# Edge phase on the Pool engine: the upper split of the loaded features folded into the end-sum stage, with the stage tables and waits adjusted to match

A Trainium2 kernel in raw Bass, reviewed for correctness before it was run.

## The reference

~~~python
import numpy as np
import jax
import jax.numpy as jnp
def _softmax(x, axis=-1):
    return jax.nn.softmax(x, axis=axis)
def _gelu(x):
    return jax.nn.gelu(x, approximate=True)
def _silu(x):
    return jax.nn.silu(x)
def _sigmoid(x):
    return jax.nn.sigmoid(x)
def _layernorm(x, axis=-1, eps=1e-05):
    m = jnp.mean(x, axis=axis, keepdims=True)
    v = jnp.var(x, axis=axis, keepdims=True)
    return (x - m) / jnp.sqrt(v + eps)
def _scatter_add(tgt, idx, src, axis=0):
    return tgt.at[idx].add(src)
def _segment_sum(src, seg, n):
    return jax.ops.segment_sum(src, seg, n)
kernel_name = 'mk_adj_resnorm_d4_adj_r2_e7beaf'
def setup_inputs(seed: int=0):
    np.random.seed(seed)
    _w = jnp.asarray
    def _rec_inputs():
        import jax
        import jax.numpy as jnp
        _gk = jax.random.key(seed)
        x = -0.0005207 + 1.001 * jax.random.normal(jax.random.fold_in(_gk, 1), (64, 128, 128), jnp.float32)
        _a = jax.random.bernoulli(jax.random.fold_in(_gk, 2), 0.015625, (64, 128, 128))
        _a = jnp.logical_or(_a, jnp.swapaxes(_a, -1, -2))
        _a = jnp.logical_or(_a, jnp.eye(128, dtype=bool))
        _af = _a.astype(jnp.float32)
        adj = _af
        _nm = jnp.ones((64, 128), dtype=bool)
        nodemask = _nm
        return (x, adj, nodemask)
    x, adj, nodemask = _rec_inputs()
    def _L0_gnn_setup():
        import jax, jax.numpy as jnp
        import numpy as np
        B, N, F, H = (16, 512, 128, 128)
        key = jax.random.key(seed)
        k1, k2, k3, k4, k5 = jax.random.split(key, 5)
        x = jax.random.normal(k1, (B, N, F), dtype=jnp.float32)
        adjacency = (jax.random.uniform(k2, (B, N, N)) < 0.05).astype(jnp.float32)
        node_mask = jax.random.uniform(k3, (B, N)) < 0.9
        W1 = jax.random.normal(k4, (F, H), dtype=jnp.float32) / np.sqrt(F)
        b1 = jnp.zeros((H,), dtype=jnp.float32)
        W2 = jax.random.normal(k5, (H, F), dtype=jnp.float32) / np.sqrt(H)
        b2 = jnp.zeros((F,), dtype=jnp.float32)
        eps = jnp.zeros((1,), dtype=jnp.float32)
        return {'x': x, 'adjacency': adjacency, 'node_mask': node_mask, 'W1': W1, 'b1': b1, 'W2': W2, 'b2': b2, 'eps': eps}
    _L0_gnn_all = _L0_gnn_setup()
    _L0_gnn_in = {k: v for k, v in _L0_gnn_all.items() if k in ('W1', 'b1', 'W2', 'b2', 'eps')}
    del _L0_gnn_all
    def _L1_gnn_setup():
        import jax, jax.numpy as jnp
        import numpy as np
        key = jax.random.key(seed)
        k1, k2, k3, k4 = jax.random.split(key, 4)
        B, N, D = (8, 1024, 128)
        embeddings = jax.random.normal(k1, (B, N, D), dtype=jnp.float32)
        adjacency_matrix = jax.random.uniform(k2, (B, N, N), dtype=jnp.float32)
        cost_matrix = jax.random.uniform(k3, (B, N, N), dtype=jnp.float32)
        W = jax.random.normal(k4, (D, 2 * D), dtype=jnp.float32) * (1.0 / np.sqrt(2 * D))
        b = jnp.zeros((D,), dtype=jnp.float32)
        return {'embeddings': embeddings, 'adjacency_matrix': adjacency_matrix, 'cost_matrix': cost_matrix, 'W': W, 'b': b}
    _L1_gnn_all = _L1_gnn_setup()
    _L1_gnn_in = {k: v for k, v in _L1_gnn_all.items() if k in ('W', 'b')}
    del _L1_gnn_all
    def _L2_gnn_setup():
        import jax, jax.numpy as jnp
        import numpy as np
        def _normalize_adjacency(adj):
            N = adj.shape[-1]
            adj_self = adj + jnp.eye(N, dtype=adj.dtype)
            rowsum = adj_self.sum(axis=2)
            d_inv_sqrt = rowsum ** (-0.5)
            d_inv_sqrt = jnp.where(jnp.isinf(d_inv_sqrt), 0.0, d_inv_sqrt)
            return adj_self * d_inv_sqrt[:, :, None] * d_inv_sqrt[:, None, :]
        key = jax.random.key(seed)
        k1, k2, k3 = jax.random.split(key, 3)
        B, N, Fin, Fout = (32, 512, 128, 128)
        x = jax.random.normal(k1, (B, N, Fin), dtype=jnp.float32)
        adj = jax.random.uniform(k2, (B, N, N), dtype=jnp.float32)
        limit = float(np.sqrt(6.0 / (Fin + Fout)))
        weight = jax.random.uniform(k3, (Fin, Fout), dtype=jnp.float32, minval=-limit, maxval=limit)
        bias = jnp.zeros((Fout,), dtype=jnp.float32)
        return {'x': x, 'adj': adj, 'weight': weight, 'bias': bias}
    _L2_gnn_all = _L2_gnn_setup()
    _L2_gnn_in = {k: v for k, v in _L2_gnn_all.items() if k in ('weight', 'bias')}
    del _L2_gnn_all
    def _L3_gnn_setup():
        import jax, jax.numpy as jnp
        import numpy as np
        B, S, H, HID = (1, 512, 128, 128)
        LN_EPS = 1e-05
        def _layernorm(y, gamma, beta):
            mu = jnp.mean(y, axis=-1, keepdims=True)
            var = jnp.mean(jnp.square(y - mu), axis=-1, keepdims=True)
            return (y - mu) * jax.lax.rsqrt(var + LN_EPS) * gamma + beta
        key = jax.random.key(seed)
        ks = jax.random.split(key, 8)
        x = jax.random.normal(ks[0], (B, S, H), dtype=jnp.float32)
        adj = jax.random.uniform(ks[1], (B, S, S), dtype=jnp.float32)
        W1 = jax.random.normal(ks[2], (2 * H, HID), dtype=jnp.float32) / np.sqrt(2 * H)
        b1 = jnp.zeros((HID,), dtype=jnp.float32)
        W2 = jax.random.normal(ks[3], (HID, HID), dtype=jnp.float32) / np.sqrt(HID)
        b2 = jnp.zeros((HID,), dtype=jnp.float32)
        gamma = jnp.ones((HID,), dtype=jnp.float32)
        beta = jnp.zeros((HID,), dtype=jnp.float32)
        return {'x': x, 'adj': adj, 'W1': W1, 'b1': b1, 'W2': W2, 'b2': b2, 'gamma': gamma, 'beta': beta}
    _L3_gnn_all = _L3_gnn_setup()
    _L3_gnn_in = {k: v for k, v in _L3_gnn_all.items() if k in ('W1', 'b1', 'W2', 'b2', 'gamma', 'beta')}
    del _L3_gnn_all
    return {'x': x, 'adj': adj, 'nodemask': nodemask, 'L0_gnn_W1': _L0_gnn_in['W1'], 'L0_gnn_b1': _L0_gnn_in['b1'], 'L0_gnn_W2': _L0_gnn_in['W2'], 'L0_gnn_b2': _L0_gnn_in['b2'], 'L0_gnn_eps': _L0_gnn_in['eps'], 'L1_gnn_W': _L1_gnn_in['W'], 'L1_gnn_b': _L1_gnn_in['b'], 'L2_gnn_weight': _L2_gnn_in['weight'], 'L2_gnn_bias': _L2_gnn_in['bias'], 'L3_gnn_W1': _L3_gnn_in['W1'], 'L3_gnn_b1': _L3_gnn_in['b1'], 'L3_gnn_W2': _L3_gnn_in['W2'], 'L3_gnn_b2': _L3_gnn_in['b2'], 'L3_gnn_gamma': _L3_gnn_in['gamma'], 'L3_gnn_beta': _L3_gnn_in['beta']}
def reference(x, adj, nodemask, L0_gnn_W1, L0_gnn_b1, L0_gnn_W2, L0_gnn_b2, L0_gnn_eps, L1_gnn_W, L1_gnn_b, L2_gnn_weight, L2_gnn_bias, L3_gnn_W1, L3_gnn_b1, L3_gnn_W2, L3_gnn_b2, L3_gnn_gamma, L3_gnn_beta):
    import jax
    import jax.numpy as jnp
    def _L0_gnn_ref(x, adjacency, node_mask, W1, b1, W2, b2, eps):
        import jax, jax.numpy as jnp
        import numpy as np
        B, N, F, H = (16, 512, 128, 128)
        x_agg = jnp.einsum('bnf,bnm->bmf', x, adjacency)
        h = (1.0 + eps) * x + x_agg
        y = jnp.maximum(h @ W1 + b1, 0.0) @ W2 + b2
        return jnp.where(node_mask[..., None], y, jnp.zeros((), dtype=y.dtype))
    def _L1_gnn_ref(embeddings, adjacency_matrix, cost_matrix, W, b):
        import jax, jax.numpy as jnp
        import numpy as np
        degree = adjacency_matrix.sum(axis=-1)[:, :, None]
        sum_neighbors = jnp.einsum('bid,bij->bjd', embeddings, cost_matrix) / degree
        concatenated = jnp.concatenate([embeddings, sum_neighbors], axis=-1)
        out = jnp.einsum('bnk,dk->bnd', concatenated, W) + b
        return jax.nn.relu(out)
    def _L2_gnn_ref(x, adj, weight, bias):
        import jax, jax.numpy as jnp
        import numpy as np
        def _normalize_adjacency(adj):
            N = adj.shape[-1]
            adj_self = adj + jnp.eye(N, dtype=adj.dtype)
            rowsum = adj_self.sum(axis=2)
            d_inv_sqrt = rowsum ** (-0.5)
            d_inv_sqrt = jnp.where(jnp.isinf(d_inv_sqrt), 0.0, d_inv_sqrt)
            return adj_self * d_inv_sqrt[:, :, None] * d_inv_sqrt[:, None, :]
        adj_norm = _normalize_adjacency(adj)
        support = jnp.einsum('bni,io->bno', x, weight)
        out = jnp.einsum('bnm,bmo->bno', adj_norm, support) + bias
        return out
    def _L3_gnn_ref(x, adj, W1, b1, W2, b2, gamma, beta):
        import jax, jax.numpy as jnp
        import numpy as np
        B, S, H, HID = (1, 512, 128, 128)
        LN_EPS = 1e-05
        def _layernorm(y, gamma, beta):
            mu = jnp.mean(y, axis=-1, keepdims=True)
            var = jnp.mean(jnp.square(y - mu), axis=-1, keepdims=True)
            return (y - mu) * jax.lax.rsqrt(var + LN_EPS) * gamma + beta
        hi = jnp.einsum('bsh,hk->bsk', x, W1[:H])
        hj = jnp.einsum('bsh,hk->bsk', x, W1[H:])
        h = jax.nn.relu(hi[:, :, None, :] + hj[:, None, :, :] + b1)
        y = jnp.einsum('bijk,kl->bijl', h, W2) + b2
        y = _layernorm(y, gamma, beta)
        out = jnp.einsum('bij,bijh->bih', adj, y)
        return out
    x = _layernorm(x + _L0_gnn_ref(x, adj, nodemask, L0_gnn_W1, L0_gnn_b1, L0_gnn_W2, L0_gnn_b2, L0_gnn_eps), axis=-1)
    x = _layernorm(x + _L1_gnn_ref(x, adj, adj, L1_gnn_W, L1_gnn_b), axis=-1)
    x = _layernorm(x + _L2_gnn_ref(x, adj, L2_gnn_weight, L2_gnn_bias), axis=-1)
    x = _layernorm(x + _L3_gnn_ref(x, adj, L3_gnn_W1, L3_gnn_b1, L3_gnn_W2, L3_gnn_b2, L3_gnn_gamma, L3_gnn_beta), axis=-1)
    return x
_drawn_inputs = setup_inputs
def setup_inputs(seed=0):
    import zlib
    import numpy as np
    out = dict(_drawn_inputs(seed))
    spreads = {'L0_gnn_b1': (0.0, 0.1),
     'L0_gnn_b2': (0.0, 0.1),
     'L1_gnn_b': (0.0, 0.1),
     'L2_gnn_bias': (0.0, 0.1),
     'L3_gnn_b1': (0.0, 0.1),
     'L3_gnn_b2': (0.0, 0.1),
     'L3_gnn_gamma': (1.0, 0.2),
     'L3_gnn_beta': (0.0, 0.1)}
    factors = {}
    for name, (base, spread) in spreads.items():
        noise = np.random.default_rng([zlib.crc32(name.encode()), seed]).standard_normal(out[name].shape)
        drawn = base * np.exp(spread * noise) if base else spread * noise
        out[name] = jnp.asarray(drawn.astype(out[name].dtype))
    for name, factor in factors.items():
        out[name] = (out[name] * factor).astype(out[name].dtype)
    return out
~~~

## The kernel before

This version passed the check below.

Parts that the change does not touch are left out, as marked.

~~~python
import concourse.bass as bass
from concourse import mybir
from contextlib import ExitStack
from functools import partial
P = 128
B = 64
GROUP = 2
GROUPS = B // GROUP
SLOTS = 4
ROUNDS = GROUPS // SLOTS
PERIOD = 24.2
APART = PERIOD / SLOTS
AGES1 = 4
UNITS = GROUPS
PERIOD3 = 16.6
GW = GROUP * P
ELL = 4
CSR = 2
SLOT_W = ELL * P
CSR_W = CSR * P
CAPACITY = CSR_W
CH = 384
TILES = CH // P
ALL_CHUNKS = -(-P * P // CH)
LN_EPS = 1e-5
FRONT = ["L0_W1", "L0_W2", "L0_b2"]
BACK = ["L1_WaT", "L1_WbT", "L2_W", "L3_W1a", "L3_W1b", "L3_W2", "L1_b", "L2_b", "L3_b2", "gamma", "beta"]
COLS = ["L0_b1", "L3_b1"]
FRONT_W = len(FRONT) * P + len(COLS)
BACK_W = len(BACK) * P
def gnn_stack(nc, x_d, a_d, at_d, mask_d, diag_d, front_d, back_d, eps_d, a_g, at_g, out_d):
# ... lines 32 to 34 left out
    ALU = mybir.AluOpType
    ACT = mybir.ActivationFunctionType
    AX = mybir.AxisListType
    hh_s = nc.dram_tensor("hh_scratch", (GROUPS, P, GROUP * 2 * P), f32).ap()
    res_s = nc.dram_tensor("res_scratch", (GROUPS, P, GW), f32).ap()
    ot_s = nc.dram_tensor("ot_scratch", (GROUPS, P, GW), bf16).ap()
    ctx = ExitStack()
    with ctx:
        def sb(name, shape, dt=f32):
            return ctx.enter_context(nc.sbuf_tensor(name, shape, dt))
        def sem(name):
            return ctx.enter_context(nc.semaphore(name))
        front = sb("front", [P, FRONT_W])
        back = sb("back", [P, BACK_W])
        C = {n: front[:, i * P:(i + 1) * P] for i, n in enumerate(FRONT)}
# ... lines 50 to 91 left out
        X, AT = slots("X"), slots("AT")
        A = slots("A")
        A0 = slots("A0_")
        AD = slots("AD")
# ... lines 96 to 127 left out
        gOT = [sb(f"gOT{q}", [P, GROUP, P], bf16) for q in K2]
        gH = [sb(f"gH{q}", [P, GROUP, 2 * P]) for q in K2]
        gHu = [sb(f"gHu{q}", [P, GROUP, 2 * P], f32r) for q in K2]
        gHl = [sb(f"gHl{q}", [P, GROUP, 2 * P], f32r) for q in K2]
        gRES = [sb(f"gRES{q}", [P, GROUP, P]) for q in K2]
        TE = [sb(f"TE{q}", [P, GROUP, ELL - 1, P], f32r) for q in K2]
        hs = [sb(f"hs{q}", [P, GROUP, P]) for q in K2]
        Qp = [sb(f"Qp{q}", [P, GROUP, P], f32r) for q in K2]
        begun = [sb(f"begun{q}", [P, GROUP, CSR_W], bf16) for q in K2]
        S = [sb(f"S{q}", [P, GROUP, CSR_W], f32r) for q in K2]
        T = [sb(f"T{q}", [P, GROUP, CSR_W], f32r) for q in K2]
        ST = [sb(f"ST{q}", [P, GROUP * CSR, P]) for q in K2]
# ... lines 140 to 165 left out
        bank = [ctx.enter_context(nc.psum_tensor(f"bank{n}", [P, 512], f32)) for n in range(8)]
# ... lines 167 to 178 left out
        COUNTS = GROUP * (P + 1)
# ... lines 180 to 205 left out
        aS, aT, abegun = run(S[0][:, :, :])[:, 0:CH], run(T[0][:, :, :])[:, 0:CH], run(begun[0][:, :, :])[:, 0:CH]
        aHu, aHl, apos = gHu[0][:, 0, :], gHl[0][:, 0, :], Qp[0][:, 0, :]
        aST, asq = ST[0][:, 0:TILES, :], sqE[0][:, 0:TILES, :]
        aWS, ayn, ahT = ym[0][:, 0, 0:TILES, :], yC[0][:, 0:TILES, :], hE[0][:, 0:CH]
# ... lines 210 to 222 left out
        s_v = sem("vector_setup_steps")
        s_scaled = sem("scaled_identity_ready")
        s_bias = sem("biases_split")
        s_tables = sem("edge_tables_ready")
# ... lines 227 to 246 left out
        got_loaded = [sem(f"got_loaded{q}") for q in K2]
        gh_loaded = [sem(f"gh_loaded{q}") for q in K2]
        gres_loaded = [sem(f"gres_loaded{q}") for q in K2]
        names3 = ["QT_psum", "TE_ready", "Qp_ready", "begun_ready", "S_psum", "S_ready", "V_psum", "T_ready", "ST_psum", "ST_ready",
                  "split_up", "split_done", "hs_ready", "HE0_psum", "HE1_psum", "HC_psum", "hE0_ready", "hE1_ready", "hC_ready",
                  "YE0_psum", "YE1_psum", "YC_psum", "sqE0_ready", "sqE1_ready", "sqC_ready", "ssE0_ready", "ssE1_ready", "ssC_ready",
                  "esd_ready", "erstd_ready", "wE_ready", "ymE0_ready", "ymE1_ready", "yC_ready", "O_psum", "half_done", "accE_ready",
# ... lines 254 to 256 left out
        last_ready, s_ones = sem("last_ready"), sem("ones_set")
        anames = ["A_loaded", "nz_done", "counted", "cnt_ready", "off_psum", "off_ready", "in_loaded", "res_loaded", "split_up", "split_done",
                  "at_high", "at_rest", "at_middle", "at_split", "rank_done", "shifted", "pos_ready", "begun_ready", "S_psum", "S_ready",
                  "ST_psum", "ST_ready", "V_psum", "T_ready", "T16_ready", "H_psum", "hT_ready", "M_psum", "WS_ready", "Y_psum", "sq_ready",
# ... lines 261 to 266 left out
        SLOT_STORED = ROUNDS * 2 * 16 + 1
# ... lines 268 to 276 left out
        def is_last(r):
            return isinstance(r, int) and r == ROUNDS - 1
        def rounds(engine, stages, once=(), counted=()):
            def all_counts(r):
                return [count(r - age) for age in range(AGES1)]
            plan = [(at, 0, i, 0, stage) for i, (at, stage) in enumerate(once)]
            for i, (at, stage) in enumerate(stages):
                for k in K4:
                    for r in range(AGES1 - int((at + APART * k) // PERIOD)):
                        plan.append((PERIOD * r + at + APART * k, 1, i, k, partial(stage, k, r, SLOTS * r + k + 1)))
            for _, _, _, _, call in sorted(plan, key=lambda x: x[:4]):
                call()
            with engine.Fori(AGES1, ROUNDS - 1) as r:
                counts = [[engine.snap(n) for n in ns] for ns in all_counts(r)]
                for age in counted:
                    for n in counts[age]:
                        engine.wait_ge(x_loaded[0], n)
                staggered(stages, r, counts, range(AGES1))
        def wait_past(engine, semaphore, n):
            if not isinstance(n, int) or n > 0:
                engine.wait_ge(semaphore, n)
        T3 = {"idx": 0, "T": 2.44, "spu": 3.82, "hs": 6.51, "beg": 7.08, "Qp": 7.27, "rows": 8.02, "spl": 8.21, "kS": 11.23, "V": 11.89,
              "g0": 12.34, "T2": 14.04, "r0": 14.78, "cols": 15.16, "gc": 15.34, "kST": 15.55, "g1": 15.81, "rc": 16.63, "r1": 17.9,
              "m0": 18.3, "mc": 19.24, "s0": 19.26, "m1": 19.31, "sqc": 20.27, "d0": 20.97, "s1": 21.21, "dc": 21.5, "d1": 23.51,
              "std": 23.58, "rec": 24.31, "w": 25.33, "x0": 25.58, "yn": 25.84, "x1": 25.92, "a1": 28.54, "a2": 29.78, "sc": 31.11,
              "tot": 33.56, "gm": 33.91, "rs": 34.76, "st": 35.78, "ag": 37.68, "fstd": 38.76, "frec": 41.49, "om": 43.47, "sh": 46.57,
              "app": 49.01, "sd0": 17.4, "sd1": 18.41}
        AGES = 4
        START3, EARLY, CATCH = 216.0, 5.0, 25.0
        FIRST = {("hs", 0): 193.88, ("hs", 1): 203.06, ("hs", 2): 228.54, ("hs", 3): 232.05, ("hs", 4): 243.91, ("hs", 5): 262.58,
                 ("idx", 0): 203.62, ("idx", 1): 219.35, ("idx", 2): 223.78, ("idx", 3): 227.16, ("idx", 4): 230.38, ("idx", 5): 242.5,
                 ("spu", 0): 204.68, ("spu", 1): 216.74, ("spu", 2): 227.57, ("spu", 3): 231.12, ("spu", 4): 240.12, ("spu", 5): 250.79,
                 ("T", 0): 210.51, ("T", 1): 220.72, ("T", 2): 225.29, ("T", 3): 228.29, ("T", 4): 238.75, ("T", 5): 252.6, ("spl", 0): 212.12,
                 ("spl", 1): 219.62, ("spl", 2): 228.58, ("spl", 3): 231.17, ("spl", 4): 246.81, ("spl", 5): 256.05, ("g0", 0): 213.17,
                 ("g0", 1): 222.01, ("g0", 2): 229.77, ("g0", 3): 240.37, ("g0", 4): 248.35, ("g0", 5): 264.13, ("r0", 0): 214.49, ("r0", 1): 222.78,
                 ("r0", 2): 235.17, ("r0", 3): 242.65, ("r0", 4): 257.85, ("r0", 5): 270.16, ("g1", 0): 215.48, ("g1", 1): 226.63, ("g1", 2): 236.52,
                 ("g1", 3): 246.3, ("g1", 4): 259.38, ("g1", 5): 273.33, ("m0", 0): 215.75, ("m0", 1): 231.91, ("m0", 2): 242.27, ("m0", 3): 253.78,
                 ("m0", 4): 268.91, ("m0", 5): 278.72, ("s0", 0): 217.68, ("s0", 1): 233.03, ("s0", 2): 242.5, ("s0", 3): 258.48, ("s0", 4): 269.81,
                 ("s0", 5): 279.23, ("r1", 0): 217.79, ("r1", 1): 226.99, ("r1", 2): 237.19, ("r1", 3): 247.9, ("r1", 4): 262.35, ("r1", 5): 275.23,
                 ("m1", 0): 218.74, ("m1", 1): 233.75, ("m1", 2): 242.41, ("m1", 3): 251.79, ("m1", 4): 270, ("m1", 5): 278.55, ("Qp", 0): 219.19,
                 ("Qp", 1): 222.1, ("Qp", 2): 226.42, ("Qp", 3): 229.35, ("Qp", 4): 239.8, ("Qp", 5): 257.03, ("beg", 0): 219.53, ("beg", 1): 224.39,
                 ("beg", 2): 225.69, ("beg", 3): 240.58, ("beg", 4): 244.47, ("beg", 5): 247.21, ("rows", 0): 219.62, ("rows", 1): 225.56,
                 ("rows", 2): 229.73, ("rows", 3): 243.06, ("rows", 4): 251.45, ("rows", 5): 263.45, ("s1", 0): 220.31, ("s1", 1): 234.83,
                 ("s1", 2): 243.22, ("s1", 3): 256.11, ("s1", 4): 271.57, ("s1", 5): 278.98, ("kS", 0): 220.61, ("kS", 1): 226.47, ("kS", 2): 229.8,
                 ("kS", 3): 243.33, ("kS", 4): 251.52, ("kS", 5): 265.07, ("d1", 0): 220.83, ("d1", 1): 235.59, ("d1", 2): 244.18, ("d1", 3): 256.72,
                 ("d1", 4): 273.08, ("d1", 5): 279.86, ("V", 0): 221.2, ("V", 1): 226.86, ("V", 2): 230.81, ("V", 3): 244.4, ("V", 4): 257.29,
                 ("V", 5): 270.11, ("T2", 0): 222.36, ("T2", 1): 227.11, ("T2", 2): 234.25, ("T2", 3): 245.11, ("T2", 4): 257.73, ("T2", 5): 272.9,
                 ("cols", 0): 223.8, ("cols", 1): 228.19, ("cols", 2): 236.96, ("cols", 3): 246.55, ("cols", 4): 261.85, ("cols", 5): 272.97,
                 ("gc", 0): 224.76, ("gc", 1): 229.1, ("gc", 2): 238.28, ("gc", 3): 247.38, ("gc", 4): 261.99, ("gc", 5): 274.28, ("kST", 0): 225.01,
                 ("kST", 1): 228.65, ("kST", 2): 242.85, ("kST", 3): 249.8, ("kST", 4): 262.68, ("kST", 5): 273.1, ("rc", 0): 226.69,
                 ("rc", 1): 230.61, ("rc", 2): 239.96, ("rc", 3): 252.32, ("rc", 4): 268.18, ("rc", 5): 278.49, ("d0", 0): 226.81, ("d0", 1): 233.03,
                 ("d0", 2): 243.62, ("d0", 3): 259.89, ("d0", 4): 271.34, ("d0", 5): 281.2, ("mc", 0): 227.65, ("mc", 1): 234.85, ("mc", 2): 244.09,
                 ("mc", 3): 258.61, ("mc", 4): 271.18, ("mc", 5): 279.83, ("sqc", 0): 227.67, ("sqc", 1): 235.25, ("sqc", 2): 244.38,
# ... lines 330 to 334 left out
                 ("x1", 1): 242.25, ("x1", 2): 248.79, ("x1", 3): 267.62, ("x1", 4): 276.89, ("yn", 0): 231.88, ("yn", 1): 243.53, ("yn", 2): 252.14,
                 ("yn", 3): 269.48, ("yn", 4): 277.82, ("a1", 0): 234.52, ("a1", 1): 246.35, ("a1", 2): 254.95, ("a1", 3): 270.26, ("a1", 4): 279.37,
                 ("a2", 0): 235.93, ("a2", 1): 247.37, ("a2", 2): 257.5, ("a2", 3): 272.64, ("a2", 4): 279.94, ("sc", 0): 242.37, ("sc", 1): 245.57,
                 ("sc", 2): 259.61, ("sc", 3): 271.96, ("sc", 4): 280.73, ("tot", 0): 243.38, ("tot", 1): 253.87, ("tot", 2): 263.28,
                 ("tot", 3): 275.49, ("gm", 0): 246.53, ("gm", 1): 262.48, ("gm", 2): 267.6, ("gm", 3): 277.83, ("rs", 0): 247.06, ("rs", 1): 263.94,
                 ("rs", 2): 273.95, ("rs", 3): 277.92, ("st", 0): 253.38, ("st", 1): 265.36, ("st", 2): 275.37, ("st", 3): 279.68, ("ag", 0): 264.75,
                 ("ag", 1): 267.12, ("ag", 2): 276.28, ("ag", 3): 280.87, ("fstd", 0): 265.45, ("fstd", 1): 268, ("fstd", 2): 278.9,
                 ("fstd", 3): 281.1, ("frec", 0): 268.55, ("frec", 1): 276.47, ("frec", 2): 280.71, ("frec", 3): 281.94, ("om", 0): 271.08,
                 ("om", 1): 276.44, ("om", 2): 277.25, ("sh", 0): 271.19, ("sh", 1): 277.18, ("sh", 2): 280.73, ("app", 0): 272.51,
                 ("app", 1): 277.83, ("app", 2): 281.76, ("sd0", 0): 214.85, ("sd0", 1): 231.01, ("sd0", 2): 241.37, ("sd0", 3): 252.88, ("sd0", 4): 268.01, ("sd0", 5): 277.82, ("sd1", 0): 217.84, ("sd1", 1): 232.85, ("sd1", 2): 241.51, ("sd1", 3): 250.89, ("sd1", 4): 269.1, ("sd1", 5): 277.65}
        COUNTED = {"cast": 216.47, "count": 216.95, "full": 218.74}
        def moment(when, of=T3.get):
            if isinstance(when, str):
                return of(when)
            return max(of(name) for name in when[:-1]) + when[-1]
        def first_moment(when, u):
            def of(name):
                then = PERIOD3 / 2 * u + T3[name]
                return FIRST.get((name, u), START3 + then - EARLY * max(0.0, 1 - then / CATCH))
            return moment(when, of)
# ... lines 355 to 395 left out
        def _(sp):
# ... lines 397 to 433 left out
            def load_h(u, q):
                sp.dma_start(run(gH[q][:, :, :]), hh_s[bass.ds(u, 1), :, :].rearrange("o p c -> p (o c)")).then_inc(gh_loaded[q], 16)
            def load_res(u, q):
                sp.dma_start(run(gRES[q][:, :, :]), res_s[bass.ds(u, 1), :, :].rearrange("o p c -> p (o c)")).then_inc(gres_loaded[q], 16)
            def first_units():
# ... lines 439 to 441 left out
                for q in K2:
                    sp.wait_ge(stored[q], 33)
                    load_h(q, q)
                    load_res(q, q)
            def next_ot(q, u, count):
                if not isinstance(u, int) or u < UNITS - 2:
                    sp.wait_ge(b["QT_psum"], count())
                    load_ot(u + 2, q)
            def next_h(q, u, count):
                if not isinstance(u, int) or u < UNITS - 2:
                    sp.wait_ge(b["split_done"], count())
                    sp.wait_ge(b["hs_ready"], count())
                    load_h(u + 2, q)
            def next_res(q, u, count):
                if not isinstance(u, int) or u < UNITS - 2:
                    sp.wait_ge(b["tout_ready"], count())
                    load_res(u + 2, q)
            def store(q, u, count):
                if isinstance(u, int) and u == UNITS - 2:
                    return
                if at_end(u):
                    sp.wait_ge(last_ready, 1)
                else:
                    sp.wait_ge(b["out_ready"], count())
                sp.dma_start(out_d[bass.ds(u * GROUP, GROUP), :, :].rearrange("g p f -> p g f"), (gRES if at_end(u) else y4)[q][:, :, :]).then_inc(out_stored[q], 16)
            dense_stages = [(24.2, next_a), (25.28, next_x), (25.66, next_at), (26.27, keep(ot, ot_s, "ot_ready", ot_stored)),
                     (58.51, keep(res, res_s, "res_ready", stored)), (69.62, keep(hh, hh_s, "hh_ready", stored))]
            edge_stages = [(("idx", 0.5), next_ot), (("spl", "hs", 1.5), next_h), (("rs", 0.8), next_res), (("app", 1), store)]
            rounds(sp, dense_stages)
            passage(dense_stages, edge_stages, once=[(ROUNDS // 2 * PERIOD + PERIOD * 3, first_units)])
            units(sp, edge_stages)
            for k in K4:
                sp.wait_ge(stored[k], SLOT_STORED)
                sp.wait_ge(ot_stored[k], ROUNDS * 16 + 1)
            sp.wait_ge(most_ready, 1)
            fullest = sp.value_load(most_i[0:1, 0:1], min_val=0, max_val=P * P)
            with sp.If(fullest > CAPACITY):
                for q in K2:
                    sp.wait_ge(out_stored[q], UNITS // 2 * 16 + 1)
                def load_adj(g):
                    sp.dma_start(aA[:, :], a_g[bass.ds(g, 1), :, :].rearrange("o p c -> p (o c)")).then_inc(a["A_loaded"], 16)
                load_adj(0)
                with sp.Fori(1, B) as g:
                    after(sp, "counted", g)
                    load_adj(g)
                after(sp, "counted", B)
                def graph(p, h, g):
                    load_adj(g)
                    sp.dma_start(gH[0][:, h, :], hh_s[bass.ds(p, 1), :, h * 2 * P:(h + 1) * 2 * P].rearrange("o p c -> p (o c)")).then_inc(a["in_loaded"], 16)
                    sp.dma_start(aAT[:, :], at_g[bass.ds(g, 1), :, :].rearrange("o p c -> p (o c)")).then_inc(a["in_loaded"], 16)
                    sp.dma_start(gRES[0][:, h, :], res_s[bass.ds(p, 1), :, h * P:(h + 1) * P].rearrange("o p c -> p (o c)")).then_inc(a["res_loaded"], 16)
# ... lines 493 to 499 left out
        def _(pool):
# ... lines 501 to 522 left out
            def halves(ap):
                return ap.rearrange("p (a f) -> p a f", f=P)
            pool.wait_ge(s_scaled, 1)
            def add_scaled(k, r, n):
                pool.wait_ge(a_loaded[k], 16 * r + 16)
# ... lines 528 to 550 left out
                nc.gpsimd.tensor_tensor(dis[:, k, :], dis0[:, k, :], hole[:, k, :], ALU.subtract).then_inc(s["dis_ready"], 1)
            def negate_mean(k, r, n):
                pool.wait_ge(s["var1"], n)
                wait_past(pool, s["shift1"], n - SLOTS)
                nc.gpsimd.tensor_tensor(mean1[k][:, :], mv[1][k][:, :, 0], minus[:, :], ALU.mult).then_inc(s["mean1"], 1)
            def make_shift(k, r, n):
                pool.wait_ge(s["mean1"], n)
                pool.wait_ge(s["rstd1"], n)
                wait_past(pool, s["x2_ready"], n - SLOTS)
                nc.gpsimd.tensor_tensor(shift1[k][:, :], mean1[k][:, :], rstd[1][k][:, :], ALU.mult).then_inc(s["shift1"], 1)
            def add_bias2(k, r, n):
                if isinstance(r, int) and r == 0:
                    pool.wait_ge(s_center, 1)
                pool.wait_ge(s["x2_ready"], n)
                wait_past(pool, s["t2_done"], n - SLOTS)
                nc.gpsimd.tensor_tensor(xb[k][:, :, :], xn[1][k][:, :, :], spread_rows(l2b[:, :]), ALU.add).then_inc(s["xb_ready"], 1)
            def residual(k, r, n):
                pool.wait_ge(s["x3_ready"], n)
                pool.wait_ge(s["sums_ready"], n)
                pool.wait_ge(stored[k], 32 * r + 1)
                nc.gpsimd.tensor_tensor(res[k][:, :, :], xn[2][k][:, :, :], bdeg[:, k, :, :], ALU.add).then_inc(s["res_ready"], 1)
            def split_upper(q, u, count):
                pool.wait_ge(s_scaled, 1)
                pool.wait_ge(gh_loaded[q], (u - q) * 8 + 16)
                wait_past(pool, b["HE1_psum"], count(2))
                wait_past(pool, b["HC_psum"], count(2))
                nc.gpsimd.tensor_copy(gHu[q][:, :, :], gH[q][:, :, :]).then_inc(b["split_up"], 1)
            def split_lower(q, u, count):
                pool.wait_ge(gh_loaded[q], (u - q) * 8 + 16)
                pool.wait_ge(b["split_up"], count())
                wait_past(pool, b["HE1_psum"], count(2))
                wait_past(pool, b["HC_psum"], count(2))
                nc.gpsimd.tensor_tensor(run(gHl[q][:, :, :]), run(gH[q][:, :, :]), run(gHu[q][:, :, :]).bitcast(f32),
                                        ALU.subtract).then_inc(b["split_done"], 1)
            def add_ends(q, u, count):
                pool.wait_ge(gh_loaded[q], (u - q) * 8 + 16)
                wait_past(pool, b["HE1_psum"], count(2))
                nc.gpsimd.tensor_tensor(hs[q][:, :, :], gH[q][:, :, 0:P], gH[q][:, :, P:2 * P], ALU.add).then_inc(b["hs_ready"], 1)
            def add_halves(q, u, count):
                if at_end(u):
                    return
                pool.wait_ge(b["ymE0_ready"], count())
                pool.wait_ge(b["ymE1_ready"], count())
                wait_past(pool, b["accE_ready"], count(1))
                nc.gpsimd.tensor_tensor(half[:, :, :, :], ym[q][:, :, 0:2, :], ym[q][:, :, 2:4, :], ALU.add).then_inc(b["half_done"], 1)
            def add_pairs(q, u, count):
                if at_end(u):
                    return
                pool.wait_ge(b["half_done"], count())
                wait_past(pool, b["tot_ready"], count(2))
                nc.gpsimd.tensor_tensor(accE[q][:, :, :], half[:, :, 0, :], half[:, :, 1, :], ALU.add).then_inc(b["accE_ready"], 1)
            def times_gamma(q, u, count):
                if at_end(u):
                    return
                pool.wait_ge(b["tot_ready"], count())
                nc.gpsimd.tensor_tensor(tot[q][:, :, :], tot[q][:, :, :], spread_rows(C["gamma"]), ALU.mult).then_inc(b["gout_done"], 1)
            def add_residual(q, u, count):
                if at_end(u):
                    return
                pool.wait_ge(gres_loaded[q], (u - q) * 8 + 16)
# ... lines 611 to 613 left out
            def weights(q, u, count):
                if at_end(u):
                    return
                if isinstance(u, int) and u == 0:
                    pool.wait_ge(most_done, 1)
                pool.wait_ge(b["erstd_ready"], count())
                wait_past(pool, b["ymE0_ready"], count(2))
                wait_past(pool, b["ymE1_ready"], count(2))
                wait_past(pool, b["yC_ready"], count(2))
                nc.gpsimd.tensor_tensor(wE[q][:, :], erstd[q][:, :], fits[:, bass.ds(u, 1), :].rearrange("p o d -> p (o d)"), ALU.mult).then_inc(b["wE_ready"], 1)
            def out_mean(q, u, count):
                pool.wait_ge(b["omv_ready"], count())
                wait_past(pool, b["oshift_ready"], count(2))
                nc.gpsimd.tensor_tensor(omean[q][:, :], omv[q][:, :, 0], minus[:, :], ALU.mult).then_inc(b["omean_ready"], 1)
            def out_shift(q, u, count):
                pool.wait_ge(b["omean_ready"], count())
                pool.wait_ge(b["orstd_done"], count())
                wait_past(pool, b["out_ready"], count(2))
                nc.gpsimd.tensor_tensor(oshift[q][:, :], omean[q][:, :], orstd[q][:, :], ALU.mult).then_inc(b["oshift_ready"], 1)
            dense_stages = [(3.9, add_scaled), (20.34, add_identity), (20.37, mark_edges), (26.78, find_holes), (28.51, keep_counts), (33.57, negate_mean),
                     (34.21, make_shift), (34.26, guard_root), (35.9, scale_adj), (37.09, add_bias2), (48.2, residual)]
            edge_stages = [("spu", split_upper), ("spl", split_lower), ("hs", add_ends), ("a1", add_halves), ("a2", add_pairs), ("gm", times_gamma),
                      ("rs", add_residual), ("w", weights), ("om", out_mean), ("sh", out_shift)]
            rounds(pool, dense_stages, counted=(1,))
            passage(dense_stages, edge_stages)
            units(pool, edge_stages, counted=(0, 1))
            pool.wait_ge(most_ready, 1)
            fullest = pool.value_load(most_i[0:1, 0:1], min_val=0, max_val=P * P)
            with pool.If(fullest > CAPACITY):
                def graph(p, h, g):
                    after(pool, "in_loaded", 32 * g + 32)
                    nc.gpsimd.tensor_tensor(halves(aHu), halves(gH[0][:, h, :]), spread_rows(zeros[:, :]), ALU.add).then_inc(a["split_up"], 1)
                    after(pool, "split_up", g + 1)
                    nc.gpsimd.tensor_tensor(aHl, gH[0][:, h, :], aHu.bitcast(f32), ALU.subtract).then_inc(a["split_done"], 1)
                    nc.gpsimd.tensor_tensor(aATs[:, 0, :], aAT[:, :], zeros[:, :], ALU.add).then_inc(a["at_high"], 1)
                    after(pool, "at_high", g + 1)
                    nc.gpsimd.tensor_tensor(rest[:, :], aAT[:, :], aATs[:, 0, :], ALU.subtract).then_inc(a["at_rest"], 1)
                    after(pool, "at_rest", g + 1)
                    nc.gpsimd.tensor_tensor(aATs[:, 1, :], rest[:, :], zeros[:, :], ALU.add).then_inc(a["at_middle"], 1)
                    after(pool, "at_middle", g + 1)
                    nc.gpsimd.tensor_tensor(aATs[:, 2, :], rest[:, :], aATs[:, 1, :], ALU.subtract).then_inc(a["at_split"], 1)
                    after(pool, "O_ready", g + 1)
                    nc.gpsimd.tensor_tensor(agout, aosb, C["gamma"], ALU.mult).then_inc(a["gamma_done"], 1)
# ... lines 657 to 661 left out
        def _(act):
# ... lines 663 to 719 left out
            def keep_Q(q, u, count):
# ... lines 721 to 724 left out
                for g in K2:
                    last = nc.scalar.activation(Qp[q][:, g, :], Q_ps[:, g, :], ACT.Identity, bias=off2[:, bass.ds(u * GROUP + g, 1)])
                last.then_inc(b["Qp_ready"], 1)
            def keep_S(q, u, count):
                act.wait_ge(b["S_psum"], count())
                wait_past(act, b["HC_psum"], count(2))
                nc.scalar.activation(S[q][:, :, :], SV_ps, ACT.Copy).then_inc(b["S_ready"], 1)
            def keep_ST(q, u, count):
# ... lines 733 to 741 left out
            def hidden_csr(q, u, count):
                act.wait_ge(b["HC_psum"], count())
                wait_past(act, b["YC_psum"], count(1))
                nc.scalar.activation(hC[:, :], run(HC_ps), ACT.Relu, bias=C["L3_b1"]).then_inc(b["hC_ready"], 1)
# ... lines 746 to 810 left out
            dense_stages = [(6.13, keep_hT), (9.59, relu_u), (18.14, ln_std(0)), (22.88, keep_xT), (25.51, keep_sums), (26.81, keep_p), (29.16, root_rowsum),
                     (32.43, ln_std(1)), (34.71, apply1), (37.63, keep_gT), (44.5, ln_std(2)), (46.32, apply2), (51.26, keep_x3T),
                     (54.46, keep_hh)]
            edge_stages = [("Qp", keep_Q), ("kS", keep_S), ("kST", keep_ST), ("r0", hidden_ell(0)),
                      ("r1", hidden_ell(1)), ("rc", hidden_csr), ("sd0", seed_ell(0)), ("sd1", seed_ell(1)), ("s0", square_ell(0)), ("s1", square_ell(1)),
                      ("sqc", square_csr), ("std", spread), ("fstd", middle_std), ("app", middle_apply)]
            rounds(act, dense_stages, once=[(PERIOD, identities)])
            passage(dense_stages, edge_stages)
            units(act, edge_stages)
            act.wait_ge(most_ready, 1)
            fullest = act.value_load(most_i[0:1, 0:1], min_val=0, max_val=P * P)
# ... lines 822 to 843 left out
        def _(dve):
# ... lines 845 to 865 left out
            then(nc.vector.tensor_scalar(w2mean[:, :], eps0[:, :], 1.0, None, ALU.add))
            nc.vector.tensor_scalar(scaled_id[:, :], ident[:, :], w2mean[:, 0:1], None, ALU.mult).then_inc(s_scaled, 1)
            def split_bias(row, bias, copies, m):
                def keep(r, ap):
# ... lines 870 to 1004 left out
            def slot_edges(q, u, count):
                dve.wait_ge(b["QT_psum"], count())
                wait_past(dve, b["HE1_psum"], count(2))
                nc.vector.tensor_tensor(TE[q][:, :, :, :], QT_ps.unsqueeze(2).to_broadcast([P, GROUP, ELL - 1, P]),
                                        odd[:, :, :].unsqueeze(1).to_broadcast([P, GROUP, ELL - 1, P]), ALU.is_equal).then_inc(b["TE_ready"], 1)
            def list_edges(q, u, count):
                dve.wait_ge(b["V_psum"], count())
                wait_past(dve, b["HC_psum"], count(2))
                nc.vector.tensor_tensor(T[q][:, :, :], SV_ps, edge7[:, :].unsqueeze(1).to_broadcast([P, GROUP, CSR_W]),
                                        ALU.is_equal).then_inc(b["T_ready"], 1)
# ... lines 1015 to 1110 left out
            dense_stages = [(5.48, find_flaws), (14.94, sum0), (15.62, stats0), (16.57, var0), (19.4, rstd0), (20.43, apply0), (26.49, degrees), (27.21, sum1a),
                     (28.48, sum1b), (30.57, stats1), (31.6, inverse_root), (31.93, var1), (32.89, rstd1), (39.51, sum2),
                     (41.27, stats2), (42.85, var2), (44.78, rstd2)]
            edge_stages = [("beg", begin), ("T", slot_edges), ("T2", list_edges), ("d0", sums_ell(0)), ("d1", sums_ell(1)), ("dc", sums_csr),
                      ("rec", invert), ("x0", weigh_ell(0)), ("x1", weigh_ell(1)), ("yn", weigh_csr),
                      ("tot", middle_total), ("st", middle_stats), ("ag", middle_var), ("frec", middle_rstd)]
            rounds(dve, dense_stages, once=[(21, split_layer1), (22, center_layer2), (26, center_layer3), (26.1, diagonal_flaws), (72, split_layer3)], counted=(1, 2, 3))
            passage(dense_stages, edge_stages, once=[(COUNTED["cast"], cast_counts), (COUNTED["full"], fullest_graph)])
            units(dve, edge_stages, counted=range(-8, 1))
            dve.wait_ge(most_ready, 1)
            fullest = dve.value_load(most_i[0:1, 0:1], min_val=0, max_val=P * P)
# ... lines 1122 to 1178 left out
        def _(pe):
# ... lines 1180 to 1278 left out
            def place_rows(q, u, count):
                pe.wait_ge(b["S_ready"], count())
                pe.wait_ge(b["Qp_ready"], count())
                for g in K2:
                    last = nc.tensor.matmul(SV_ps[:, g, :], Qp[q][:, g, :], S[q][:, g, :], start=True, stop=True)
                last.then_inc(b["V_psum"], 1)
            def start_columns(q, u, count):
# ... lines 1286 to 1290 left out
            def gather_ell(g):
                def stage(q, u, count):
# ... lines 1293 to 1301 left out
                    edges, same = run(TE[q][:, g, :, :]), run(ident3[:, :, :])
                    nc.tensor.matmul(HE_ps[:, P:SLOT_W], gHu[q][:, g, P:2 * P], edges, start=True, stop=False)
                    nc.tensor.matmul(HE_ps[:, P:SLOT_W], gHl[q][:, g, P:2 * P], edges, start=False, stop=False)
                    nc.tensor.matmul(HE_ps[:, P:SLOT_W], gHu[q][:, g, 0:P], same, start=False, stop=False)
                    nc.tensor.matmul(HE_ps[:, P:SLOT_W], gHl[q][:, g, 0:P], same, start=False, stop=True)
                    nc.tensor.transpose(HE_ps[:, 0:P], hs[q][:, g, :], ident[:, :]).then_inc(b[f"HE{g}_psum"], 1)
                return stage
            def gather_csr(q, u, count):
# ... lines 1310 to 1314 left out
                for g in K2:
                    nc.tensor.matmul(HC_ps[:, g, :], gHu[q][:, g, 0:P], S[q][:, g, :], start=True, stop=False)
                    nc.tensor.matmul(HC_ps[:, g, :], gHl[q][:, g, 0:P], S[q][:, g, :], start=False, stop=False)
                    nc.tensor.matmul(HC_ps[:, g, :], gHu[q][:, g, P:2 * P], T[q][:, g, :], start=False, stop=False)
                    last = nc.tensor.matmul(HC_ps[:, g, :], gHl[q][:, g, P:2 * P], T[q][:, g, :], start=False, stop=True)
                last.then_inc(b["HC_psum"], 1)
            def project(ps, hidden, tiles, done, seeded=False):
                if not seeded:
# ... lines 1323 to 1359 left out
            dense_stages = [(5.87, hidden0), (7.19, mlp0a), (12.19, mlp0b), (21.57, count_row), (22.18, turn1), (24.73, project1), (36.61, aggregate2),
                     (38.48, project2), (49.49, turn3), (54.26, project3)]
            edge_stages = [("idx", indices), ("rows", start_rows), ("V", place_rows), ("cols", start_columns), ("g0", gather_ell(0)),
                      ("g1", gather_ell(1)), ("gc", gather_csr), ("m0", mlp_ell(0)), ("m1", mlp_ell(1)), ("mc", mlp_csr),
                      ("sc", scatter)]
            rounds(pe, dense_stages)
            pe.wait_ge(s_ident, 1)
            passage(dense_stages, edge_stages, once=[(COUNTED["count"], count_graphs)])
            units(pe, edge_stages)
            pe.wait_ge(most_ready, 1)
            fullest = pe.value_load(most_i[0:1, 0:1], min_val=0, max_val=P * P)
# ... lines 1371 to 1408 left out
def kernel(x, adj, nodemask, L0_gnn_W1, L0_gnn_b1, L0_gnn_W2, L0_gnn_b2, L0_gnn_eps, L1_gnn_W, L1_gnn_b,
# ... lines 1410 to 1418 left out
    w3 = np.asarray(L3_gnn_W1)
    def rows(*vectors):
        return [np.broadcast_to(np.asarray(v).reshape(1, P), (P, P)) for v in vectors]
    def side_by_side(parts):
        return np.ascontiguousarray(np.concatenate([np.asarray(m) for m in parts], axis=1))
    cols = [np.asarray(L0_gnn_b1).reshape(P, 1), np.asarray(L3_gnn_b1).reshape(P, 1)]
    first = side_by_side([L0_gnn_W1, L0_gnn_W2] + rows(L0_gnn_b2) + cols)
    consts = side_by_side([w1[:, :P].T, w1[:, P:].T, L2_gnn_weight, w3[:P], w3[P:], L3_gnn_W2]
                          + rows(L1_gnn_b, L2_gnn_bias, L3_gnn_b2, L3_gnn_gamma, L3_gnn_beta))
# ... lines 1428 to 1435 left out
    ap = {n: nc.dram_tensor(n, a.shape, mybir.dt.from_np(a.dtype), kind="ExternalInput").ap() for n, a in arrays.items()}
    out = nc.dram_tensor("out", (B, P, P), mybir.dt.float32, kind="ExternalOutput").ap()
# ... lines 1438 to 1442 left out
~~~

## The change

The edge layer splits each loaded `gH` tile into an f32r upper part `gHu` and a remainder `gHl`, and also forms the end sum `hs`. The change drops the separate `split_upper` stage and issues its copy inside `add_ends`, directly after the sum, so that one set of waits serves both instructions. `add_ends` gains the `HC_psum` wait that the copy needs, the "spu" entries leave `T3` and `FIRST`, and the reload of `gH` is timed from "spl" alone.

~~~diff
--- before.py
+++ after.py
@@ -294,9 +294,9 @@
                 staggered(stages, r, counts, range(AGES1))
         def wait_past(engine, semaphore, n):
             if not isinstance(n, int) or n > 0:
                 engine.wait_ge(semaphore, n)
-        T3 = {"idx": 0, "T": 2.44, "spu": 3.82, "hs": 6.51, "beg": 7.08, "Qp": 7.27, "rows": 8.02, "spl": 8.21, "kS": 11.23, "V": 11.89,
+        T3 = {"idx": 0, "T": 2.44, "hs": 6.51, "beg": 7.08, "Qp": 7.27, "rows": 8.02, "spl": 8.21, "kS": 11.23, "V": 11.89,
               "g0": 12.34, "T2": 14.04, "r0": 14.78, "cols": 15.16, "gc": 15.34, "kST": 15.55, "g1": 15.81, "rc": 16.63, "r1": 17.9,
               "m0": 18.3, "mc": 19.24, "s0": 19.26, "m1": 19.31, "sqc": 20.27, "d0": 20.97, "s1": 21.21, "dc": 21.5, "d1": 23.51,
               "std": 23.58, "rec": 24.31, "w": 25.33, "x0": 25.58, "yn": 25.84, "x1": 25.92, "a1": 28.54, "a2": 29.78, "sc": 31.11,
               "tot": 33.56, "gm": 33.91, "rs": 34.76, "st": 35.78, "ag": 37.68, "fstd": 38.76, "frec": 41.49, "om": 43.47, "sh": 46.57,
@@ -304,9 +304,8 @@
         AGES = 4
         START3, EARLY, CATCH = 216.0, 5.0, 25.0
         FIRST = {("hs", 0): 193.88, ("hs", 1): 203.06, ("hs", 2): 228.54, ("hs", 3): 232.05, ("hs", 4): 243.91, ("hs", 5): 262.58,
                  ("idx", 0): 203.62, ("idx", 1): 219.35, ("idx", 2): 223.78, ("idx", 3): 227.16, ("idx", 4): 230.38, ("idx", 5): 242.5,
-                 ("spu", 0): 204.68, ("spu", 1): 216.74, ("spu", 2): 227.57, ("spu", 3): 231.12, ("spu", 4): 240.12, ("spu", 5): 250.79,
                  ("T", 0): 210.51, ("T", 1): 220.72, ("T", 2): 225.29, ("T", 3): 228.29, ("T", 4): 238.75, ("T", 5): 252.6, ("spl", 0): 212.12,
                  ("spl", 1): 219.62, ("spl", 2): 228.58, ("spl", 3): 231.17, ("spl", 4): 246.81, ("spl", 5): 256.05, ("g0", 0): 213.17,
                  ("g0", 1): 222.01, ("g0", 2): 229.77, ("g0", 3): 240.37, ("g0", 4): 248.35, ("g0", 5): 264.13, ("r0", 0): 214.49, ("r0", 1): 222.78,
                  ("r0", 2): 235.17, ("r0", 3): 242.65, ("r0", 4): 257.85, ("r0", 5): 270.16, ("g1", 0): 215.48, ("g1", 1): 226.63, ("g1", 2): 236.52,
@@ -465,9 +464,9 @@
                     sp.wait_ge(b["out_ready"], count())
                 sp.dma_start(out_d[bass.ds(u * GROUP, GROUP), :, :].rearrange("g p f -> p g f"), (gRES if at_end(u) else y4)[q][:, :, :]).then_inc(out_stored[q], 16)
             dense_stages = [(24.2, next_a), (25.28, next_x), (25.66, next_at), (26.27, keep(ot, ot_s, "ot_ready", ot_stored)),
                      (58.51, keep(res, res_s, "res_ready", stored)), (69.62, keep(hh, hh_s, "hh_ready", stored))]
-            edge_stages = [(("idx", 0.5), next_ot), (("spl", "hs", 1.5), next_h), (("rs", 0.8), next_res), (("app", 1), store)]
+            edge_stages = [(("idx", 0.5), next_ot), (("spl", 1.5), next_h), (("rs", 0.8), next_res), (("app", 1), store)]
             rounds(sp, dense_stages)
             passage(dense_stages, edge_stages, once=[(ROUNDS // 2 * PERIOD + PERIOD * 3, first_units)])
             units(sp, edge_stages)
             for k in K4:
@@ -568,14 +567,8 @@
                 pool.wait_ge(s["x3_ready"], n)
                 pool.wait_ge(s["sums_ready"], n)
                 pool.wait_ge(stored[k], 32 * r + 1)
                 nc.gpsimd.tensor_tensor(res[k][:, :, :], xn[2][k][:, :, :], bdeg[:, k, :, :], ALU.add).then_inc(s["res_ready"], 1)
-            def split_upper(q, u, count):
-                pool.wait_ge(s_scaled, 1)
-                pool.wait_ge(gh_loaded[q], (u - q) * 8 + 16)
-                wait_past(pool, b["HE1_psum"], count(2))
-                wait_past(pool, b["HC_psum"], count(2))
-                nc.gpsimd.tensor_copy(gHu[q][:, :, :], gH[q][:, :, :]).then_inc(b["split_up"], 1)
             def split_lower(q, u, count):
                 pool.wait_ge(gh_loaded[q], (u - q) * 8 + 16)
                 pool.wait_ge(b["split_up"], count())
                 wait_past(pool, b["HE1_psum"], count(2))
@@ -584,9 +577,11 @@
                                         ALU.subtract).then_inc(b["split_done"], 1)
             def add_ends(q, u, count):
                 pool.wait_ge(gh_loaded[q], (u - q) * 8 + 16)
                 wait_past(pool, b["HE1_psum"], count(2))
+                wait_past(pool, b["HC_psum"], count(2))
                 nc.gpsimd.tensor_tensor(hs[q][:, :, :], gH[q][:, :, 0:P], gH[q][:, :, P:2 * P], ALU.add).then_inc(b["hs_ready"], 1)
+                nc.gpsimd.tensor_copy(gHu[q][:, :, :], gH[q][:, :, :]).then_inc(b["split_up"], 1)
             def add_halves(q, u, count):
                 if at_end(u):
                     return
                 pool.wait_ge(b["ymE0_ready"], count())
@@ -631,9 +626,9 @@
                 wait_past(pool, b["out_ready"], count(2))
                 nc.gpsimd.tensor_tensor(oshift[q][:, :], omean[q][:, :], orstd[q][:, :], ALU.mult).then_inc(b["oshift_ready"], 1)
             dense_stages = [(3.9, add_scaled), (20.34, add_identity), (20.37, mark_edges), (26.78, find_holes), (28.51, keep_counts), (33.57, negate_mean),
                      (34.21, make_shift), (34.26, guard_root), (35.9, scale_adj), (37.09, add_bias2), (48.2, residual)]
-            edge_stages = [("spu", split_upper), ("spl", split_lower), ("hs", add_ends), ("a1", add_halves), ("a2", add_pairs), ("gm", times_gamma),
+            edge_stages = [("spl", split_lower), ("hs", add_ends), ("a1", add_halves), ("a2", add_pairs), ("gm", times_gamma),
                       ("rs", add_residual), ("w", weights), ("om", out_mean), ("sh", out_shift)]
             rounds(pool, dense_stages, counted=(1,))
             passage(dense_stages, edge_stages)
             units(pool, edge_stages, counted=(0, 1))
~~~

## The check

The check is the build for the chip, then a run in the instruction-level simulator with its race detector on. The run must end, and the outputs must be finite and agree with the reference within bounds. The ways it can end:

A. it passes
B. a data race: two accesses to the same memory (SBUF, PSUM or DRAM) that nothing orders, a PSUM bank conflict among them
C. a semaphore race: a wait that different increments can meet, or an increment or clear that is not ordered with a wait and can change what the wait sees
D. deadlock or hang: instructions wait on each other for ever, whether the build finds the cycle, the simulator stops, or the run times out
E. NaN or inf turns up in an output or on the way
F. wrong values: finite, but they differ from the reference by more than the check allows
G. a read of memory that was never written or still holds another tile's data, or an access out of bounds
H. the build refuses the kernel: no space, an operand or instruction that the hardware rules do not allow, or a check of the builder such as low-precision accumulation
I. the chip stops the program with an error

## The review, before the run

**Program order on Pool (most risk).** `split_lower` has `pool.wait_ge(b["split_up"], count())` among its opening waits. After the change the only edge-phase increment of `split_up` is in `add_ends`, on the same engine: `nc.gpsimd.tensor_copy(gHu[q]...).then_inc(b["split_up"], 1)`. A Pool wait blocks everything emitted after it on Pool; the Trainium skill's "TensorE: Matmul & The Clock Gate" gives GpSimdE a strict FIFO queue. For every unit, therefore, "hs" must be emitted before "spl".

Emission order comes from the time tables. In the steady loop `T3` has "hs" at 6.51 and "spl" at 8.21, which is right. In the passage, `first_moment` takes `FIRST.get((name, u), ...)`, and `FIRST` holds explicit times for units 0 to 5:

| unit | hs | spl | old spu |
|---|---|---|---|
| 0 | 193.88 | 212.12 | 204.68 |
| 1 | 203.06 | 219.62 | 216.74 |
| 2 | 228.54 | 228.58 | 227.57 |
| 3 | 232.05 | 231.17 | 231.12 |
| 4 | 243.91 | 246.81 | 240.12 |
| 5 | 262.58 | 256.05 | 250.79 |

Before the change "spu" preceded "spl" in all six units, although "hs" followed "spl" in units 3 and 5. Nothing required "hs" to come first then. Now "hs" carries the increment, and its times were not moved.

At unit 3, `split_lower` is emitted at 231.17 and `add_ends` at 232.05. The names in `b` are not indexed by `q`, so `count()` should be 4 there. Only `add_ends` of units 0, 1 and 2 come earlier, so `split_up` stands at 3. The fourth increment sits behind the wait on the same engine. Counting per parity gives the same result: the wait needs 2 and unit 1 has given 1.

Pool then stops. `split_done` never covers unit 3, so PE's gather at ("g0", 3) = 240.37 should starve, and so should SP's `next_h` for that unit. Unit 5 has the same inversion by 6.53.

The body of `passage` is not shown. The escape would be a reordering there that ignores `FIRST`, but `first_moment` exists to apply that table and `rounds` sorts its plan plainly by time.

**`gHu` reuse.** The new copy overwrites what PE reads in `gather_ell` and `gather_csr`. `add_ends` waits for `HE1_psum` and now `wait_past(pool, b["HC_psum"], count(2))`, the same pair as the removed stage. HE1 follows HE0 on PE. Safe.

**The added wait does not close a cycle.** ("gc", 1) at 229.1 precedes ("hs", 3) at 232.05, and ("gc", 3) at 247.38 precedes ("hs", 5) at 262.58. In steady state "gc" at 15.34 precedes the "hs" of two units later, 16.6 + 6.51 = 23.11.

**`gH` reload.** `next_h` still waits for both `split_done` and `hs_ready`. `split_done` implies `split_up` through `split_lower`, so all three readers have finished. Moving its time from max("spl", "hs") + 1.5 to "spl" + 1.5 changes SP's order only; at unit 3 it becomes 232.67. Safe by semaphore.

**Dropped `s_scaled` wait.** Pool already executes `pool.wait_ge(s_scaled, 1)` in its prologue, so the stage's copy of it was redundant.

**Two instructions in `add_ends`.** They share the input `gH` and write different tiles, `hs` and `gHu`. Neither reads the other, so no wait is needed between them.

**Counts.** There is one increment each of `hs_ready`, `split_up` and `split_done` per unit, as before.

**Removed table name.** "spu" is gone from `T3`, `FIRST` and the Pool stage list, and no visible line still looks it up.

**Numerics, layout, space.** The copy and the subtraction are unchanged in operands and dtype, and no tile is added.

**Least trust:** the order of `split_lower` and `add_ends` for units 3 and 5 in the passage.

Chances: A 0.04, B 0.01, C 0.01, D 0.91, E 0.005, F 0.01, G 0.005, H 0.01, I 0.00.

Forecast: D

## The result

The version deadlocked.

~~~text
DeadlockException: Deadlock detected!
simulate(): machine quiescent with 9 timeline(s) still parked — deadlock:
  core 0 I-1760: parked on SemWait { wait: SyncWait { sync_type: semaphore, id: 208, ant_name: Some("u_split_up"), wait_mode: sem_ge_imm, wait_value: Some(4), wait_reg: None }, receive_overhead_ns: 8 }
  core 0 I-3247: parked on SemWait { wait: SyncWait { sync_type: semaphore, id: 229, ant_name: Some("u_ymE0_ready"), wait_mode: sem_ge_imm, wait_value: Some(2), wait_reg: None }, receive_overhead_ns: 8 }
  core 0 I-3249: parked on DeviceAcquire { device: Engine { engine: Activation, component: WAIT_STAGE }, role: OTHER, parts: DeviceParts { mask: 65535, mode: 0 } }
  core 0 I-3251: parked on DeviceAcquire { device: Engine { engine: Activation, component: WAIT_STAGE }, role: OTHER, parts: DeviceParts { mask: 65535, mode: 0 } }
  core 0 I-5438: parked on SemWait { wait: SyncWait { sync_type: semaphore, id: 228, ant_name: Some("u_wE_ready"), wait_mode: sem_ge_imm, wait_value: Some(2), wait_reg: None }, receive_overhead_ns: 7 }
  core 0 I-5440: parked on DeviceAcquire { device: Engine { engine: DVE, component: WAIT_STAGE }, role: OTHER, parts: DeviceParts { mask: 65535, mode: 0 } }
  core 0 I-5442: parked on DeviceAcquire { device: Engine { engine: DVE, component: WAIT_STAGE }, role: OTHER, parts: DeviceParts { mask: 65535, mode: 0 } }
  core 0 I-578: parked on SemWait { wait: SyncWait { sync_type: semaphore, id: 209, ant_name: Some("u_split_done"), wait_mode: sem_ge_imm, wait_value: Some(4), wait_reg: None }, receive_overhead_ns: 0 }
  core 0 I-7548: parked on SemWait { wait: SyncWait { sync_type: semaphore, id: 209, ant_name: Some("u_split_done"), wait_mode: sem_ge_imm, wait_value: Some(4), wait_reg: None }, receive_overhead_ns: 12 }
  Core 0: PL waits for an instruction of its own.
  The program has branches, so an instruction said to be still to come may never run.
  Core 0: PL is stuck at I-1760 (EventSemaphore, just before kernel.py:576): u_split_up (Sem208) is 3 and must be >= 4. PL I-1766 (TensorCopy, kernel.py:583) would add 1, but comes 4 instructions after this wait, on the same engine; 10 more instructions would add to it.
  Core 0: SP is stuck at I-578 (EventSemaphore, just before kernel.py:434): u_split_done (Sem209) is 3 and must be >= 4. PL I-1761 (TensorTensor, kernel.py:576) would add 1, but comes 1 instruction after I-1760, where PL is stuck; 10 more instructions would add to it.
[cut]
~~~

## The repair

A later version passed the same check. Against the failing version:

~~~diff
--- before.py
+++ after.py
@@ -300,19 +300,19 @@
               "m0": 18.3, "mc": 19.24, "s0": 19.26, "m1": 19.31, "sqc": 20.27, "d0": 20.97, "s1": 21.21, "dc": 21.5, "d1": 23.51,
               "std": 23.58, "rec": 24.31, "w": 25.33, "x0": 25.58, "yn": 25.84, "x1": 25.92, "a1": 28.54, "a2": 29.78, "sc": 31.11,
               "tot": 33.56, "gm": 33.91, "rs": 34.76, "st": 35.78, "ag": 37.68, "fstd": 38.76, "frec": 41.49, "om": 43.47, "sh": 46.57,
               "app": 49.01, "sd0": 17.4, "sd1": 18.41}
         AGES = 4
         START3, EARLY, CATCH = 216.0, 5.0, 25.0
         FIRST = {("hs", 0): 193.88, ("hs", 1): 203.06, ("hs", 2): 228.54, ("hs", 3): 232.05, ("hs", 4): 243.91, ("hs", 5): 262.58,
                  ("idx", 0): 203.62, ("idx", 1): 219.35, ("idx", 2): 223.78, ("idx", 3): 227.16, ("idx", 4): 230.38, ("idx", 5): 242.5,
                  ("T", 0): 210.51, ("T", 1): 220.72, ("T", 2): 225.29, ("T", 3): 228.29, ("T", 4): 238.75, ("T", 5): 252.6, ("spl", 0): 212.12,
-                 ("spl", 1): 219.62, ("spl", 2): 228.58, ("spl", 3): 231.17, ("spl", 4): 246.81, ("spl", 5): 256.05, ("g0", 0): 213.17,
+                 ("spl", 1): 219.62, ("spl", 2): 229.04, ("spl", 3): 232.55, ("spl", 4): 246.81, ("spl", 5): 263.08, ("g0", 0): 213.17,
                  ("g0", 1): 222.01, ("g0", 2): 229.77, ("g0", 3): 240.37, ("g0", 4): 248.35, ("g0", 5): 264.13, ("r0", 0): 214.49, ("r0", 1): 222.78,
                  ("r0", 2): 235.17, ("r0", 3): 242.65, ("r0", 4): 257.85, ("r0", 5): 270.16, ("g1", 0): 215.48, ("g1", 1): 226.63, ("g1", 2): 236.52,
                  ("g1", 3): 246.3, ("g1", 4): 259.38, ("g1", 5): 273.33, ("m0", 0): 215.75, ("m0", 1): 231.91, ("m0", 2): 242.27, ("m0", 3): 253.78,
                  ("m0", 4): 268.91, ("m0", 5): 278.72, ("s0", 0): 217.68, ("s0", 1): 233.03, ("s0", 2): 242.5, ("s0", 3): 258.48, ("s0", 4): 269.81,
                  ("s0", 5): 279.23, ("r1", 0): 217.79, ("r1", 1): 226.99, ("r1", 2): 237.19, ("r1", 3): 247.9, ("r1", 4): 262.35, ("r1", 5): 275.23,
                  ("m1", 0): 218.74, ("m1", 1): 233.75, ("m1", 2): 242.41, ("m1", 3): 251.79, ("m1", 4): 270, ("m1", 5): 278.55, ("Qp", 0): 219.19,
                  ("Qp", 1): 222.1, ("Qp", 2): 226.42, ("Qp", 3): 229.35, ("Qp", 4): 239.8, ("Qp", 5): 257.03, ("beg", 0): 219.53, ("beg", 1): 224.39,
                  ("beg", 2): 225.69, ("beg", 3): 240.58, ("beg", 4): 244.47, ("beg", 5): 247.21, ("rows", 0): 219.62, ("rows", 1): 225.56,
                  ("rows", 2): 229.73, ("rows", 3): 243.06, ("rows", 4): 251.45, ("rows", 5): 263.45, ("s1", 0): 220.31, ("s1", 1): 234.83,
~~~

## Why

**The fault.** `split_lower` has `pool.wait_ge(b["split_up"], count())` among its opening waits. The change moved the only edge-phase increment of that semaphore into `add_ends`, in the line `nc.gpsimd.tensor_copy(gHu[q][:, :, :], gH[q][:, :, :]).then_inc(b["split_up"], 1)`. Both stages run on Pool. For every unit, "hs" therefore has to be emitted before "spl".

The passage takes its times from `FIRST`, and the change removed the "spu" entries there without touching "hs" or "spl". Units 0, 1, 2 and 4 have "hs" first. Unit 3 has "spl" at 231.17 and "hs" at 232.05. Unit 5 has "spl" at 256.05 and "hs" at 262.58. The old table put "spu" before "spl" in all six units, so the inversion was harmless until "hs" took over the increment.

**How the message comes about.** The `add_ends` of units 0, 1 and 2 raise `u_split_up` to 3. Unit 3's `split_lower` comes next and needs 4. In Pool's code order the waiter is I-1760, the wait just before kernel.py:576. The holder is I-1766, the TensorCopy at kernel.py:583, which comes after it. Pool is in order, so I-1766 can never start. The tool reports exactly this: value 3, required 4, and the next increment "4 instructions after this wait, on the same engine".

The other stops follow from this one. I-1761, the subtraction that raises `u_split_done`, sits behind I-1760. SP is stuck at I-578, wanting `u_split_done` at 4. That wait is placed just before kernel.py:434, the DMA of `load_h`, which fits `next_h`. I-7548 waits for the same value. Its engine is not printed, but a PE gather is the likely owner.

The wait on `u_wE_ready` at 2 needs the second `weights`, which is a Pool stage. The wait on `u_ymE0_ready` at 2 is consistent with being downstream of that. The "w" rows of `FIRST` are left out above, so the position of that `weights` behind I-1760 is inferred.

**The repair.** It changes three "spl" times and nothing else. Each becomes its "hs" time plus about 0.5.

- Unit 3 goes from 231.17 to 232.55, against "hs" at 232.05. This removes the reported deadlock.
- Unit 5 goes from 256.05 to 263.08, against "hs" at 262.58. This removes a second inversion of the same kind. The failing run stopped at unit 3 and never reached it. A version with only unit 3 corrected was not run.
- Unit 2 goes from 228.58 to 229.04, against "hs" at 228.54. That order was already right by 0.04, so this edit has no part in the deadlock.

The repair is a cure. The wait on `split_up` stays, and the increment it needs now precedes it on Pool in every unit listed. Since `next_h` is timed at `("spl", 1.5)`, its emission on SP moves with these entries, to 234.05 for unit 3. That is a side effect; no run shows whether it mattered.

**Not settled.** The body of `passage` is left out. That it follows the order of `FIRST` is shown by the stuck instruction and by a repair consisting only of table entries.

## On a chip

The fault would hang a chip as well: Pool would wait for an increment that only a later Pool instruction makes, and the run would end in a timeout. This rests on the order in the code and the tool's message, and on the Trainium skill's "Debugging Trainium Hangs", which lists an unsatisfiable set of semaphore waits as a cause of kernel hangs; no chip run is shown.

## The review in hindsight

The review was right in letter, place and numbers. The deciding step was to set the "hs", "spl" and old "spu" times of all six units side by side, after noting that the producer and the waiter of `split_up` now share one in-order engine. It counted the semaphore to 3 against a wait for 4 at unit 3, as the tool then printed, and predicted that SP's `next_h` would starve on `split_done`.

It also gave a second count per parity, wait 2 against 1. The printed wait of 4 shows that one counter serves both parities, as the review took to be the case from the names in `b`.

One small gap is real: it followed the stall to PE and SP only. `weights` is also a Pool stage and feeds `wE_ready`, so waiters on that semaphore were bound to stop if their `weights` came after the stuck wait; the run shows one parked on it.

## What to carry to other kernels

When an increment moves from one stage to another on the engine that also waits for it, compare the emission order of the two stages for every unit, not only in the steady loop. Here the steady table `T3` was in order, while the start-up table `FIRST` inverted units 3 and 5. An inversion between two stages can be harmless until the earlier one waits, directly or through other stages, for the later one, so entries that a diff leaves untouched need reading too. Semaphore totals do not show this fault: there was still one increment per unit, only too late on its own engine.
